# A change to a kernel

A Trainium2 kernel in raw Bass. Each change is traced through the code before it is run; then its result is given, and at the end why.

## The inputs

From the reference program:

~~~python
kernel_name = 'mk_vit_tower_cls_d2_tok_img768_r4_31c7b2'
~~~

The reference program's inputs, by name, type and shape:

~~~text
x: float32 [32, 3, 128, 128]
cls_tok: float32 [1, 1, 192]
L0_tok_a1_n1g: float32 [147]
L0_tok_a1_n1b: float32 [147]
L0_tok_a1_kqvw: float32 [147, 192]
L0_tok_a1_kqvb: float32 [192]
L0_tok_a1_projw: float32 [64, 64]
L0_tok_a1_projb: float32 [64]
L0_tok_a1_n2g: float32 [64]
L0_tok_a1_n2b: float32 [64]
L0_tok_a1_w1: float32 [64, 64]
L0_tok_a1_b1: float32 [64]
L0_tok_a1_w2: float32 [64, 64]
L0_tok_a1_b2: float32 [64]
L0_tok_a1_w: float32 [32, 64]
L0_tok_a2_n1g: float32 [576]
L0_tok_a2_n1b: float32 [576]
L0_tok_a2_kqvw: float32 [576, 192]
L0_tok_a2_kqvb: float32 [192]
L0_tok_a2_projw: float32 [64, 64]
L0_tok_a2_projb: float32 [64]
L0_tok_a2_n2g: float32 [64]
L0_tok_a2_n2b: float32 [64]
L0_tok_a2_w1: float32 [64, 64]
L0_tok_a2_b1: float32 [64]
L0_tok_a2_w2: float32 [64, 64]
L0_tok_a2_b2: float32 [64]
L0_tok_a2_w: float32 [32, 64]
L0_tok_proj_w: float32 [576, 192]
L0_tok_proj_b: float32 [192]
L0_attn_QW_w: float32 [192, 192]
L0_attn_QW_b: float32 [192]
L0_attn_KW_w: float32 [192, 192]
L0_attn_KW_b: float32 [192]
L0_attn_VW_w: float32 [192, 192]
L0_attn_VW_b: float32 [192]
L0_attn_OW_w: float32 [192, 192]
L0_attn_OW_b: float32 [192]
L0_ffn_ln1_g: float32 [192]
L0_ffn_ln1_b: float32 [192]
L0_ffn_qkv_w: float32 [576, 192]
L0_ffn_proj_w: float32 [192, 192]
L0_ffn_proj_b: float32 [192]
L0_ffn_ln2_g: float32 [192]
L0_ffn_ln2_b: float32 [192]
L0_ffn_gate_w: float32 [8, 192]
L0_ffn_gate_b: float32 [8]
L0_ffn_w1: float32 [8, 768, 192]
L0_ffn_b1: float32 [8, 768]
L0_ffn_w2: float32 [8, 192, 768]
L0_ffn_b2: float32 [8, 192]
L1_attn_A_w1: float32 [192, 384]
L1_attn_A_b1: float32 [384]
L1_attn_A_w2: float32 [384, 16]
L1_attn_A_b2: float32 [16]
L1_attn_B_w1: float32 [192, 384]
L1_attn_B_b1: float32 [384]
L1_attn_B_w2: float32 [384, 16]
L1_attn_B_b2: float32 [16]
L1_attn_C_w1: float32 [192, 384]
L1_attn_C_b1: float32 [384]
L1_attn_C_w2: float32 [384, 16]
L1_attn_C_b2: float32 [16]
L1_attn_d_w1: float32 [192, 192]
L1_attn_d_b1: float32 [192]
L1_attn_d_w2: float32 [192, 192]
L1_attn_d_b2: float32 [192]
L1_attn_D_param: float32 [192]
L1_attn_log_dt: float32 [192]
L1_ffn_Wg: float32 [8, 192]
L1_ffn_bg: float32 [8]
L1_ffn_W1: float32 [8, 469, 192]
L1_ffn_W2: float32 [8, 469, 192]
L1_ffn_W3: float32 [8, 192, 469]
~~~

## The kernel

This version passes the check below. Parts that the changes do not touch are left out, as marked.

~~~python
from contextlib import ExitStack
import concourse.bass as bass
from concourse import mybir
from concourse.alu_op_type import AluOpType as ALU
ACT = mybir.ActivationFunctionType
F32 = mybir.dt.float32
I32, U32 = mybir.dt.int32, mybir.dt.uint32
AX_X = mybir.AxisListType.X
PARTS = 128
BANK = 512
IMAGES, CHANNELS, SIDE = 32, 3, 128
EMB, FEATS = 64, 32
# ... lines 13 to 15 left out
def spread(ap, axis, n):
    shape = list(ap.shape)
    return ap.unsqueeze(axis).broadcast_to(shape[:axis] + [n] + shape[axis:])
def wait(eng, sem, n):
    if not isinstance(n, int) or n > 0:
        eng.wait_ge(sem, n)
# ... lines 22 to 24 left out
    def sbuf(self, name, shape, dtype=F32):
        return self.ctx.enter_context(self.nc.sbuf_tensor(f"{self.name}_{name}", shape, dtype))
# ... lines 27 to 33 left out
    nc.gpsimd.affine_select(out=ident[:], in_=ident[:], compare_op=ALU.not_equal, fill=1.0, base=0,
                            pattern=[[-1, PARTS]], channel_multiplier=1).then_inc(done, 1)
# ... lines 36 to 64 left out
def performer(nc, name, src, dst, w, first, image=None):
    quads = 2 if first else 1
    tiles = 4 * quads
    steps = IMAGES if first else IMAGES // 2
# ... lines 69 to 72 left out
    rem = dim - 126
    taps = 9
    early = 1 if first else 2
    COLS = 256
    with ExitStack() as ctx:
        st = Stage(nc, ctx, name)
        ps = st.psum()
        ident = st.sbuf("ident", [PARTS, PARTS])
        W = st.sbuf("W", [PARTS, len(ktiles), COLS])
        Wrem = st.sbuf("Wrem", [PARTS, 4, COLS]) if first else None
        projw1 = st.sbuf("projw1", [EMB + 1, EMB + 1])
        w1 = st.sbuf("w1", [PARTS, PARTS])
        w2 = st.sbuf("w2", [PARTS, PARTS])
        b1 = st.sbuf("b1", [PARTS, 1])
        b2 = st.sbuf("b2", [PARTS, EMB])
        projb = st.sbuf("projb", [PARTS, EMB])
        mask = st.sbuf("mask", [PARTS, 4])
        mhalf = st.sbuf("mhalf", [PARTS, 8])
        epst = st.sbuf("eps", [PARTS, 8])
        X = [st.sbuf(f"X{p}", [PARTS, 21, 35] if first else [PARTS, 4, dim]) for p in range(2)]
# ... lines 93 to 99 left out
                sp.sem_inc(s["load"], 1)
                wait(sp, s["tail"], 2 * (i - 1))
            sp.sem_inc(s["load"], 1)
# ... lines 103 to 255 left out
        hT = st.sbuf("hT", [PARTS, quads if first else nkt, BANK])
        RQ = st.sbuf("RQ", [PARTS, BANK])
        sq = st.sbuf("sq", [PARTS, tiles, 2, EMB])
        xd = st.sbuf("xd", [PARTS, tiles, 2])
        v1 = st.sbuf("v1", [PARTS, tiles, EMB + 1])
        z = st.sbuf("z", [PARTS, 2, tiles, FEATS])
        kpq = st.sbuf("kpq", [PARTS, 2, tiles, FEATS])
        kvT = st.sbuf("kvT", [EMB + 1, 4, FEATS])
        BD = st.sbuf("BD", [PARTS, 4, EMB + 1])
        den = st.sbuf("den", [PARTS, tiles])
        rden = st.sbuf("rden", [PARTS, tiles])
        vp = st.sbuf("vp", [PARTS, tiles, EMB])
        y = st.sbuf("y", [PARTS, tiles, EMB])
        yb = st.sbuf("yb", [PARTS, tiles, EMB])
        stats2 = st.sbuf("stats2", [PARTS, tiles, 6])
        mv2 = st.sbuf("mv2", [PARTS, tiles, 2])
        rstd2 = st.sbuf("rstd2", [PARTS, tiles])
        yn = st.sbuf("yn", [PARTS, tiles, EMB])
        yT = st.sbuf("yT", [PARTS, tiles // 2, PARTS])
        G = st.sbuf("G", [PARTS, tiles // 2, PARTS])
        O = [st.sbuf(f"O{p}", [PARTS, tiles, EMB]) for p in range(2)]
        BDz = st.sbuf("BDz", [IMAGES, 33 * EMB])
        half = tiles // 2 * PARTS
# ... lines 279 to 282 left out
        def bank(b, n=BANK):
            return ps[:, b * BANK:b * BANK + n]
        TB = (0, 1) if first else (4, 5, 0, 4, 5)
        KQ = [ps[:, (2 + 2 * q) * BANK:(4 + 2 * q) * BANK].rearrange("p (t c) -> p t c", c=COLS) for q in range(quads)]
        KV, KP = ps[0:EMB + 1, 6 * BANK:6 * BANK + own * FEATS], ps[:, 6 * BANK + 64:6 * BANK + 64 + EMB + 1]
        NUM = [ps[:, 6 * BANK + 192:6 * BANK + 192 + 4 * (EMB + 1)].rearrange("p (t c) -> p t c", c=EMB + 1),
               ps[:, 7 * BANK:7 * BANK + 4 * (EMB + 1)].rearrange("p (t c) -> p t c", c=EMB + 1)]
# ... lines 290 to 293 left out
        def live(i):
            return 0 <= i < steps if isinstance(i, int) else True
        def schedule(eng, body):
            for t in range(6):
                body(t, t % 2)
            with eng.Fori(6, steps, 2) as t:
                body(t, 0)
                body(t + 1, 1)
            for t in range(steps, steps + 4):
                body(t, t % 2)
# ... lines 304 to 314 left out
            def store(i, p):
                sp.wait_ge(s["fin"], i + 1)
                sp.sem_inc(s["load"], 1)
                if first:
                    for ob in range(4):
                        sp.dma_start(dram(dst, i * pic + (33 + 1 + 8 * ob) * EMB, [(33 * EMB, 32), (1, 8 * EMB)]),
                                     O[p][32 * ob:32 * ob + 32, :, :]).then_inc(s["out%d" % p], 16)
                else:
                    for im in range(2):
                        for tl in range(2):
                            sp.dma_start(dram(dst, (2 * i + im) * pic + (17 * (1 + 8 * tl) + 1) * EMB,
                                              [(17 * EMB, 8), (EMB, 16), (1, EMB)]), O[p][:, 2 * im + tl, :]).then_inc(s["out%d" % p], 16)
# ... lines 327 to 346 left out
            def inverse_root(i, aggr, eps, done, mvt, out):
                pool.wait_ge(s[aggr], tiles * (i + 1))
                nc.gpsimd.tensor_tensor(out[:], mvt[:, :, 1], epst[:, 0:tiles], ALU.add).then_inc(s[eps], 1)
                pool.wait_ge(s[eps], i + 1)
                nc.gpsimd.tensor_tensor(out[:], out[:], mhalf[:, 0:tiles], ALU.pow).then_inc(s[done], 1)
# ... lines 352 to 361 left out
                    nc.gpsimd.tensor_tensor(yb[:], y[:], spread(b2[:], 1, tiles), ALU.add).then_inc(s["yb"], 1)
# ... lines 363 to 368 left out
                        nc.gpsimd.tensor_tensor(out, tail, spread(spread(mv[:, :, 0], 2, 3), 3, 7), ALU.subtract).then_inc(s["tail"], 1)
                        pool.wait_ge(s["tail"], 2 * t + 1)
                        nc.gpsimd.tensor_tensor(hR[:, :, 0:rem], hR[:, :, 0:rem], spread(rstd[:], 2, rem), ALU.mult).then_inc(s["tail"], 1)
# ... lines 372 to 385 left out
            def aggregate(i):
                for j in range(tiles):
                    nc.vector.bn_aggr(mv[:, j, :], stats[:, j, :, :].rearrange("p a b -> p (a b)")).then_inc(s["aggr"], 1)
# ... lines 389 to 395 left out
            def exponent(i, q):
                tl = slice(4 * q, 4 * q + 4)
                dve.wait_ge(s["sq"], quads * i + q + 1)
                nc.vector.reduce_sum(xd[:, tl, :], sq[:, tl, :, :], axis=AX_X).then_inc(s["xd"], 1)
                dve.wait_ge(s["xd"], quads * i + q + 1)
                wait(dve, s["exp"], i)
                dve.wait_ge(s["v"], quads * i + q + 1)
                nc.vector.tensor_tensor(z[:, :, tl, :].rearrange("p a t f -> p t a f"), KQ[q][:, :, 3 * EMB:COLS].rearrange("p t (a f) -> p t a f", a=2),
                                        spread(xd[:, tl, :], 3, FEATS), ALU.subtract).then_inc(s["z"], 1)
# ... lines 405 to 411 left out
                    nc.vector.tensor_scalar(den[:, 4 * q:4 * q + 4], NUM[q][:, :, EMB], 1e-8 * FEATS, None, ALU.add).then_inc(s["den"], 1)
# ... lines 413 to 425 left out
            def aggregate2(i):
                for j in range(tiles):
                    nc.vector.bn_aggr(mv2[:, j, :], stats2[:, j, :]).then_inc(s["aggr2"], 1)
            def normalise2(i):
                dve.wait_ge(s["rstd2"], i + 1)
                wait(dve, s["yt"], i)
                for j in range(tiles):
                    last = nc.vector.tensor_scalar(yn[:, j, :], y[:, j, :], mv2[:, j, 0:1], rstd2[:, j:j + 1], ALU.subtract, ALU.mult)
                last.then_inc(s["norm2"], 1)
            def finish(i, p):
                dve.wait_ge(s["m2"], i + 1)
                dve.wait_ge(s["yb"], i + 1)
                wait(dve, s["out%d" % p], twice(16 * out_dmas, i - 2, p))
                nc.vector.tensor_tensor(O[p][:].rearrange("p t e -> p (t e)"), bank(1, half), yb[:].rearrange("p t e -> p (t e)"),
                                        ALU.add).then_inc(s["fin"], 1)
# ... lines 441 to 448 left out
                    dve.wait_ge(s["stat2"], tiles * (l + 1))
                    dve.sem_inc(s["gate"], 1)
# ... lines 451 to 454 left out
                    dve.wait_ge(s["stat"], tiles * (t + 1))
                    dve.sem_inc(s["gate"], 1)
# ... lines 457 to 467 left out
        def _(act):
            def body(t, p):
# ... lines 470 to 482 left out
                def squares(q):
                    tl = slice(4 * q, 4 * q + 4)
                    act.wait_ge(s["kq"], quads * m + q + 1)
                    wait(act, s["xd"], quads * m)
                    nc.scalar.activation(sq[:, tl, :, :].rearrange("p t a e -> p t (a e)"), KQ[q][:, :, 0:2 * EMB], ACT.Square,
                                         scale=0.5 ** 0.5).then_inc(s["sq"], 1)
                    wait(act, s["kv"], m)
                    wait(act, s["vp"], m)
                    if isinstance(m, int) and m == 0:
                        act.wait_ge(s["ones"], 1)
                    nc.scalar.copy(v1[:, tl, 0:EMB], KQ[q][:, :, 2 * EMB:3 * EMB]).then_inc(s["v"], 1)
                if live(m) and quads == 2:
                    squares(0)
                if live(k):
                    act.wait_ge(s["kv"], k + 1)
                    kv = KV.rearrange("p (i f) -> p i f", f=FEATS)
# ... lines 499 to 512 left out
        def _(pe):
# ... lines 514 to 541 left out
            cuts = [[(0, 0), (0, 1), (0, 2), (0, 3)], [(1, 0), (1, 1)], [(1, 2)], [(1, 3)]] if quads == 2 else \
# ... lines 543 to 562 left out
            def body(t, p):
# ... lines 564 to 587 left out
                    nc.tensor.matmul(KP, kvT[:].rearrange("p r f -> p (r f)"), projw1[:], start=True, stop=True).then_inc(s["kp"], 1)
# ... lines 589 to 604 left out
                    nc.tensor.matmul(bank(0, half), w1[:], yT[:].rearrange("p t c -> p (t c)"), start=True, stop=True).then_inc(s["m1"], 1)
# ... lines 606 to 614 left out
                if live(l):
                    pe.wait_ge(s["gelu"], l + 1)
                    wait(pe, s["fin"], l)
                    for j in range(tiles // 2):
                        last = nc.tensor.matmul(bank(1)[:, PARTS * j:PARTS * j + PARTS], G[:, j, :], w2[:], start=True, stop=True)
                    last.then_inc(s["m2"], 1)
            schedule(pe, body)
def patches(nc, name, image, rows_c, dst, w):
    quads, tiles, steps = 2, 8, IMAGES
    KERN, MAIN, REM, SLOT = 147, 126, 21, 32
    COLS = 256
# ... lines 626 to 629 left out
    half = tiles // 2 * PARTS
    with ExitStack() as ctx:
        st = Stage(nc, ctx, name)
        ps = st.psum()
        ident = st.sbuf("ident", [PARTS, PARTS])
        W = st.sbuf("W", [PARTS, COLS])
        Wrem = st.sbuf("Wrem", [PARTS, COLS])
        projw1 = st.sbuf("projw1", [EMB + 1, EMB + 1])
        w1 = st.sbuf("w1", [PARTS, PARTS])
        w2 = st.sbuf("w2", [PARTS, PARTS])
        b1 = st.sbuf("b1", [PARTS, 1])
        b2 = st.sbuf("b2", [PARTS, EMB])
# ... lines 642 to 650 stand in the diff
        SPANS = ((2, 33), (0, 35), (0, 35), (0, 34))
        def copy(eng, i, p):
            eng.dma_start(dram(rows_c, i * IMG + 2 * LINE, [(SIDE, CHANNELS), (LINE, SIDE), (1, SIDE)]),
                          dram(image, i * (CHANNELS * SIDE * SIDE), [(SIDE * SIDE, CHANNELS), (SIDE, SIDE), (1, SIDE)])).then_inc(s["copied%d" % p], 16)
        def load(eng, i, p):
            wait(eng, s["norm"], i - 1)
            eng.sem_inc(s["load"], 1)
            eng.wait_ge(s["copied%d" % p], twice(16, i, p))
            eng.sem_inc(s["load"], 1)
            for ob, (x0, n) in enumerate(SPANS):
                eng.dma_start(X[p][32 * ob:32 * ob + 32, :, x0:x0 + n],
                              dram(rows_c, i * IMG + 32 * ob - 2 + x0, [(4 * LINE, 32), (SIDE, 21), (1, n)])).then_inc(s["x_in%d" % p], 16)
        with ExitStack() as ctx2:
            s2 = Stage(nc, ctx2, name + "_prep")
            s_w, s_v, s_id, s_ready, s_small, s_clear, s_mask, s_raw, s_gain, s_mean, s_wide, s_kq, s_kqs, s_feat, s_wb, s_b1, s_row, s_gb, s_pad = (
                s2.sem(n) for n in ("w", "v", "id", "ready", "small", "clear", "mask", "raw", "gain", "mean", "wide", "kq", "kqs", "feat", "wb", "b1", "row", "gb", "pad"))
            gb = s2.sbuf("gb", [2, KERN])
            gbp = s2.sbuf("gbp", [2, MAIN + PARTS])
# ... lines 669 to 791 left out
            def _(pe):
# ... lines 793 to 799 left out
                rem, main = ps[:, 0:3 * EMB], ps[0:MAIN, BANK:BANK + 3 * EMB]
# ... lines 801 to 812 left out
                nc.tensor.transpose(ps[:, 4 * BANK:4 * BANK + PARTS], Wrem[:, 0:2 * EMB], ident[:]).then_inc(s_kq, 1)
                pe.wait_ge(s_wb, 1)
                for n, rows in enumerate((MAIN, PARTS)):
                    pe.wait_ge(s_kqs, n + 1)
                    nc.tensor.matmul(ps[0:rows, (5 + n) * BANK:(5 + n) * BANK + 2 * FEATS], WT[:, n, 0:rows], WB[:], start=True, stop=True).then_inc(s_feat, 1)
                pe.wait_ge(s_small, 1)
                nc.tensor.matmul(ps[:, 7 * BANK:7 * BANK + 1], w1[:], n2b[:, 0:1], start=True, stop=True).then_inc(s_b1, 1)
                pe.wait_ge(s_row, 1)
                nc.tensor.matmul(ps[0:EMB + 1, 7 * BANK + PARTS:7 * BANK + PARTS + EMB], pbcol[:], projw1[0:EMB, 0:EMB], start=True, stop=True).then_inc(s_b1, 1)
                pe.wait_ge(s_mask, 3)
                pe.wait_ge(s_row, 3)
                nc.tensor.matmul(ps[:, 7 * BANK + 2 * PARTS:7 * BANK + 3 * PARTS], C64[:], w1[:], start=True, stop=True).then_inc(s_b1, 1)
        H = st.sbuf("H", [PARTS, tiles, MAIN])
        R = st.sbuf("R", [PARTS, tiles, SLOT])
        stats = st.sbuf("stats", [PARTS, tiles, 6])
        mv = st.sbuf("mv", [PARTS, tiles, 2])
        rstd = st.sbuf("rstd", [PARTS, tiles])
        hT = st.sbuf("hT", [PARTS, quads, BANK])
        RQ = st.sbuf("RQ", [PARTS, BANK])
        sq = st.sbuf("sq", [PARTS, tiles, 2, EMB])
        xd = st.sbuf("xd", [PARTS, tiles, 2])
        v1 = [st.sbuf(f"v1{p}", [PARTS, tiles, EMB + 1]) for p in range(2)]
# ... lines 835 to 841 stand in the diff
        yb = st.sbuf("yb", [PARTS, tiles, EMB])
        stats2 = st.sbuf("stats2", [PARTS, tiles, 6])
        mv2 = st.sbuf("mv2", [PARTS, tiles, 2])
        rstd2 = st.sbuf("rstd2", [PARTS, tiles])
        yn = st.sbuf("yn", [PARTS, tiles, EMB])
        yT = st.sbuf("yT", [PARTS, tiles // 2, PARTS])
        G = st.sbuf("G", [PARTS, tiles // 2, PARTS])
        O = [st.sbuf(f"O{p}", [PARTS, tiles, EMB]) for p in range(2)]
        BDz = st.sbuf("BDz", [IMAGES, 33 * EMB])
        def bank(b, n=BANK):
            return ps[:, b * BANK:b * BANK + n]
        KQ = [ps[:, (2 + 2 * q) * BANK:(4 + 2 * q) * BANK].rearrange("p (t c) -> p t c", c=COLS) for q in range(quads)]
# ... lines 854 to 875 stand in the diff
            pic = 33 * 33 * EMB
            def border():
                sp.wait_ge(s["zero"], 1)
                sp.dma_start(dram(dst, 0, [(pic, IMAGES), (1, 33 * EMB)]), BDz[:]).then_inc(s["border"], 16)
                sp.dma_start(dram(dst, 33 * EMB, [(pic, IMAGES), (33 * EMB, 32), (1, EMB)]),
                             BDz[:, 0:32 * EMB].rearrange("p (a b) -> p a b", b=EMB)).then_inc(s["border"], 16)
            def store(i, p):
                sp.wait_ge(s["fin"], i + 1)
                sp.sem_inc(s["load"], 1)
                for ob in range(4):
                    sp.dma_start(dram(dst, i * pic + (33 + 1 + 8 * ob) * EMB, [(33 * EMB, 32), (1, 8 * EMB)]),
                                 O[p][32 * ob:32 * ob + 32, :, :]).then_inc(s["out%d" % p], 16)
            def body(t, p):
                if live(t + 1) and not (isinstance(t, int) and t < EARLY - 1):
                    copy(sp, t + 1, 1 - p)
                if live(t) and not (isinstance(t, int) and t < EARLY):
# ... lines 892 to 900 stand in the diff
        @block.gpsimd
        def _(pool):
            nc.gpsimd.memset(R[:], 0.0).then_inc(s["ones"], 1)
            for p in range(2):
                nc.gpsimd.memset(v1[p][:, :, EMB:EMB + 1], 1.0).then_inc(s["ones"], 1)
# ... lines 906 to 911 stand in the diff
                pool.wait_ge(s[eps], i + 1)
# ... lines 913 to 957 stand in the diff
                    nc.vector.tensor_scalar(den[:, b, :], NUM[b][:, :, EMB], 1e-8 * FEATS, None, ALU.add).then_inc(s["den"], 1)
                dve.wait_ge(s["den"], 2 * (i + 1))
# ... lines 960 to 973 stand in the diff
                dve.wait_ge(s["rstd2"], i + 1)
                wait(dve, s["yt"], i)
                nc.vector.tensor_tensor(yn[:], y[:], spread(rstd2[:], 2, EMB), ALU.mult).then_inc(s["norm2"], 1)
            def finish(i, p):
                dve.wait_ge(s["m2"], i + 1)
                dve.wait_ge(s["yb"], i + 1)
                wait(dve, s["out%d" % p], twice(16 * OUT_DMAS, i - 2, p))
# ... lines 981 to 1160 stand in the diff
def project(nc, src, dst, w, b, cls):
    steps, dim, taps = IMAGES // 2, 576, 9
    ktiles = [(128 * k, 128) for k in range(4)] + [(512, 65)]
    with ExitStack() as ctx:
        st = Stage(nc, ctx, "proj")
        ps = st.psum()
        ident = st.sbuf("ident", [PARTS, PARTS])
        W = st.sbuf("W", [PARTS, 5, DIM])
        DEPTH = 4
        X = [st.sbuf(f"X{p}", [PARTS, dim + 1]) for p in range(DEPTH)]
        XT = st.sbuf("XT", [PARTS, 5, PARTS])
        O = [st.sbuf(f"O{p}", [PARTS, DIM]) for p in range(2)]
        s_w, s_id, s_ones, s_cls = st.sem("w"), st.sem("id"), st.sem("ones"), st.sem("cls")
# ... lines 1174 to 1178 left out
        def _(sp):
            sp.dma_start(dram(dst, 0, [(SEQ * DIM, IMAGES), (1, DIM)]), dram(cls, 0, [(0, IMAGES), (1, DIM)])).then_inc(s_cls, 16)
            for odd in range(2):
                p0, count = EMB * odd, taps // 2 + 1 - odd
                sp.dma_start(W[p0:p0 + EMB, 0:count, :], dram(w, odd * DIM, [(taps * DIM, EMB), (2 * DIM, count), (1, DIM)])).then_inc(s_w, 16)
            sp.dma_start(W[EMB:EMB + 1, 4, :], dram(b, 0, [(DIM, 1), (1, DIM)])).then_inc(s_w, 16)
            def load(i):
# ... lines 1186 to 1252 left out
HEADS = 12
def attention(nc, name, src, raw, rows, known, stats, w, second):
    HG = 6
    with ExitStack() as ctx:
        st = Stage(nc, ctx, name)
        ident = st.sbuf("ident", [PARTS, PARTS])
        WT = st.sbuf("WT", [HALF + 1, 2, 4, DIM])
        mask = st.sbuf("mask", [HALF, HG])
# ... lines 1261 to 1266 left out
        with ExitStack() as ctx2:
# ... lines 1268 to 1277 left out
            COLS, NCH, WB = 416, 5, 4
# ... lines 1279 to 1301 left out
            def _(pool):
# ... lines 1303 to 1305 left out
                nc.gpsimd.affine_select(out=mask[:], in_=mask[:], compare_op=ALU.is_ge, fill=0.0, base=0,
                                        pattern=[[-16, HG]], channel_multiplier=1).then_inc(s_mask, 1)
                pool.wait_ge(s_mask, 2)
                nc.gpsimd.affine_select(out=mask[:], in_=mask[:], compare_op=ALU.is_ge, fill=0.0, base=15,
                                        pattern=[[16, HG]], channel_multiplier=-1).then_inc(s_mask, 1)
# ... lines 1311 to 1385 left out
        with ExitStack() as ctx2:
            s2 = Stage(nc, ctx2, name + "_images")
            ps = s2.psum()
            PAIRS, MAIN, SLOTS = IMAGES // 2, SEQ - 1, HEADS
# ... lines 1390 to 1560 left out
STATE = 16
# ... lines 1562 to 1565 left out
    def __init__(self, nc, st, ps, src, rows, xT, ident, xn, affine=None, raw=None, known=None):
        self.nc, self.ps, self.src, self.rows, self.xT, self.ident, self.xn = nc, ps, src, rows, xT, ident, xn
# ... lines 1568 to 1574 left out
        self.loaded, self.gains, self.ident_done, self.consts, self.stat, self.moment, self.root, self.normed, self.in_psum, self.turned = (
            st.sem("norm_" + n) for n in ("loaded", "gains", "ident", "consts", "stat", "moment", "root", "normed", "in_psum", "turned"))
# ... lines 1577 to 1626 left out
    def copy(self, act):
        if self.affine:
            act.wait_ge(self.gains, 64)
        for n in range(self.COPIES):
            g, kb = n // 2, n % 2
            act.wait_ge(self.in_psum, n + 1)
            out = self.xT[0:HALF, kb, self.PER * TILE * g:self.PER * TILE * (g + 1)]
            got = self.ps[0:HALF, (1 + n % self.BANKS) * BANK:(1 + n % self.BANKS) * BANK + self.PER * TILE]
            if self.affine:
                self.nc.scalar.activation(out, got, ACT.Identity, scale=self.gb[:, 0, kb:kb + 1], bias=self.gb[:, 1, kb:kb + 1]).then_inc(self.turned, 1)
            else:
                self.nc.scalar.copy(out, got).then_inc(self.turned, 1)
def state_space(nc, name, rows, known, stats, gains, bandc, w):
# ... lines 1640 to 1643 left out
    COLS = IMAGES * SPAN
    HCOLS = COLS // 2
    NCH = DIM // 8
# ... lines 1647 to 1653 left out
    with ExitStack() as ctx:
        st = Stage(nc, ctx, name)
        ident = st.sbuf("ident", [PARTS, PARTS])
# ... lines 1657 to 1661 left out
        yT = st.sbuf("yT", [HALF, 2, TOKENS])
# ... lines 1663 to 1841 left out
        with ExitStack() as ctx2:
# ... lines 1843 to 1845 left out
            X = [s2.sbuf(f"X{p}", [PARTS, HCOLS]) for p in range(2)]
# ... lines 1847 to 1964 left out
    cut = hidden if gated else 384
# ... lines 1966 to 1969 left out
        st = Stage(nc, ctx, name)
# ... lines 1971 to 1974 left out
        ident = st.sbuf("ident", [PARTS, PARTS])
# ... lines 1976 to 2279 left out
            def live(i):
                return 0 <= i < ntiles if isinstance(i, int) else True
            def schedule(eng, body):
                for t in range(RING):
                    body(t, t)
                with eng.Fori(RING, ntiles - RING + 1, RING) as t:
                    for n in range(RING):
                        body(t + n, n)
                for t in range(ntiles, ntiles + 2):
                    body(t, t % RING)
# ... lines 2290 to 2437 left out
                def finish(k, n):
                    p = n % 2
                    if not gated:
                        e = expert(dve, k)
                    dve.wait_ge(s_l2, k + 1)
                    if not isinstance(k, int) or k >= 2:
                        dve.wait_ge(s_out[p], 16 * (k // 2) if isinstance(k, int) else (k - p) * 8)
                    if gated:
                        nc.vector.tensor_tensor(Y[p][:], made(p), X[n][:, DIM:2 * DIM], ALU.add).then_inc(s_y, 1)
                    else:
                        nc.vector.tensor_tensor(Y[p][:], made(p), B2[:, bass.ds(e, 1), :].rearrange("p a c -> p (a c)"), ALU.add).then_inc(s_y, 1)
# ... lines 2449 to 2514 left out
    first = {"w": {c: (a["L0_attn_" + c.upper() + "W_w"], 0) for c in "qkvo"}, "b": {c: a["L0_attn_" + c.upper() + "W_b"] for c in "qkvo"}}
# ... lines 2516 to 2550 left out
~~~

## The check

Each version is built for the chip and then run in the instruction-level simulator with its race detector on. The run must end, and the outputs must be finite and agree with the reference within bounds. A version can fail by a data race, a semaphore race, a deadlock, NaN or inf, wrong values, a read of memory that it has not written, or a refusal by the build. The simulator fills memory that was never written with NaN and refuses most reads of bytes that still belong to an earlier tile.

## Change 1, to the kernel above

~~~diff
--- before.py
+++ after.py
@@ -642,9 +642,10 @@
         mhalf = st.sbuf("mhalf", [PARTS, 8])
         epst = st.sbuf("eps", [PARTS, 8])
         X = [st.sbuf(f"X{p}", [PARTS, 21, 35]) for p in range(2)]
-        names = ("x_in0", "x_in1", "out0", "out1", "border", "stat", "aggr", "eps1", "rstd1", "norm", "trans", "tback", "rem", "kq", "sq", "v", "xd", "z", "exp",
-                 "kv", "kvs", "qt", "rq", "kp", "kps", "num", "den", "rden", "ymul", "y", "yb", "stat2", "aggr2",
-                 "eps2", "rstd2", "norm2", "yt", "yts", "m1", "gelu", "m2", "fin", "ones", "zero", "tail", "load", "gate", "edge", "tails", "copied0", "copied1")
+        names = ("x_in0", "x_in1", "out0", "out1", "copied0", "copied1", "border", "edge", "zero", "ones", "load", "gate",
+                 "stat", "aggr", "eps1", "rstd1", "tail", "norm", "tr", "tm0", "tm1", "rem", "th0", "th1", "tails", "kq0", "kq1",
+                 "sq0", "sq1", "v0", "v1", "xd0", "xd1", "z0", "z1", "exp", "kv", "kvs", "qt", "rq", "kp", "kps", "num", "den", "rden", "ymul", "y", "yb",
+                 "stat2", "aggr2", "eps2", "rstd2", "norm2", "yt", "yts", "m1", "gelu", "m2", "fin")
         s = {n: st.sem(n) for n in names}
         def twice(each, i, p):
             return each * (i - p + 2) // 2 if isinstance(i, int) else (i - p) * (each // 2) + each
@@ -835,7 +836,8 @@
         z = st.sbuf("z", [PARTS, 2, tiles, FEATS])
         kpq = st.sbuf("kpq", [PARTS, 2, tiles, FEATS])
         kvT = st.sbuf("kvT", [EMB + 1, 4, FEATS])
-        KPs = st.sbuf("KPs", [PARTS, EMB + 1])
+        BD = st.sbuf("BD", [PARTS, 4, EMB + 1])
+        mask = st.sbuf("mask", [PARTS, 4])
         den = st.sbuf("den", [PARTS, 2, 4])
         rden = st.sbuf("rden", [PARTS, 2, 4])
         y = st.sbuf("y", [PARTS, tiles, EMB])
@@ -854,22 +856,23 @@
         KV, KP = ps[0:EMB + 1, 6 * BANK:6 * BANK + FEATS], ps[:, 6 * BANK + 64:6 * BANK + 64 + EMB + 1]
         NUM = [ps[:, 6 * BANK + 192:6 * BANK + 192 + 4 * (EMB + 1)].rearrange("p (t c) -> p t c", c=EMB + 1),
                ps[:, 7 * BANK:7 * BANK + 4 * (EMB + 1)].rearrange("p (t c) -> p t c", c=EMB + 1)]
-        def every_other(t, b):
-            return t.rearrange("p (c b) e -> p b c e", b=2)[:, b]
         def window(p, j):
             return X[p][:, :, 4 * j:4 * j + 7]
         def windows(p, r0, n):
             return bass.AP(X[p][:].tensor, 35 * r0, [list(X[p][:].ap[0]), [4, tiles], [35, n], [1, 7]])
         def live(i):
             return 0 <= i < steps if isinstance(i, int) else True
-        def schedule(eng, body, end=steps):
-            for t in range(6):
+        def schedule(eng, body, lag, end=steps):
+            first = lag + 2 + lag % 2
+            for t in range(first):
                 body(t, t % 2)
-            with eng.Fori(6, end, 2) as t:
+            with eng.Fori(first, end, 2) as t:
                 body(t, 0)
                 body(t + 1, 1)
-            for t in range(end, steps + 4):
+            for t in range(end, steps + lag):
                 body(t, t % 2)
+        def upto(n):
+            return min(n, steps) if isinstance(n, int) else n
         block = ctx.enter_context(nc.Block())
         @block.sync
         def _(sp):
@@ -892,9 +895,9 @@
                     load(sp, t, p)
                 if isinstance(t, int) and t == 1:
                     border()
-                if live(t - 4):
-                    store(t - 4, p)
-            schedule(sp, body, steps - 2)
+                if live(t - 7):
+                    store(t - 7, 1 - p)
+            schedule(sp, body, 7, steps - 2)
             sp.wait_ge(s["border"], 32)
             for p in range(2):
                 sp.wait_ge(s["out%d" % p], 16 * OUT_DMAS * steps // 2)
@@ -906,6 +909,13 @@
             pool.wait_ge(s["ones"], 3)
             nc.gpsimd.memset(R[:, :, 0:1], 1.0).then_inc(s["ones"], 1)
             nc.gpsimd.memset(BDz[:], 0.0).then_inc(s["zero"], 1)
+            nc.gpsimd.memset(mask[:], 1.0).then_inc(s["ones"], 1)
+            pool.wait_ge(s["ones"], 5)
+            nc.gpsimd.affine_select(out=mask[:], in_=mask[:], compare_op=ALU.is_ge, fill=0.0, base=0,
+                                    pattern=[[-SLOT, 4]], channel_multiplier=1).then_inc(s["ones"], 1)
+            pool.wait_ge(s["ones"], 6)
+            nc.gpsimd.affine_select(out=mask[:], in_=mask[:], compare_op=ALU.is_ge, fill=0.0, base=SLOT - 1,
+                                    pattern=[[SLOT, 4]], channel_multiplier=-1).then_inc(s["ones"], 1)
             def inverse_root(i, aggr, eps, done, mvt, out):
                 pool.wait_ge(s[aggr], tiles * (i + 1))
                 nc.gpsimd.tensor_tensor(out[:], mvt[:, :, 1], epst[:], ALU.add).then_inc(s[eps], 1)
@@ -913,45 +923,51 @@
                 nc.gpsimd.tensor_tensor(out[:], out[:], mhalf[:], ALU.pow).then_inc(s[done], 1)
             def body(t, p):
                 l = t - 3
-                if live(l):
-                    inverse_root(l, "aggr2", "eps2", "rstd2", mv2, rstd2)
                 if live(t):
                     wait(pool, s["norm"], t)
                     inverse_root(t, "aggr", "eps1", "rstd1", mv, rstd)
                     pool.wait_ge(s["rstd1"], t + 1)
-                    wait(pool, s["trans"], 3 * t)
+                    wait(pool, s["tr"], t)
                     nc.gpsimd.tensor_tensor(R[:, :, 1:1 + REM].rearrange("p t (a b) -> p t a b", b=7), windows(p, 18, 3),
                                             spread(spread(rstd[:], 2, 3), 3, 7), ALU.mult).then_inc(s["tail"], 1)
+                    wait(pool, s["tm0"], t)
+                    wait(pool, s["tm1"], t)
                     nc.gpsimd.tensor_tensor(H[:].rearrange("p t (a b) -> p t a b", b=7), windows(p, 0, 18),
                                             spread(spread(rstd[:], 2, 18), 3, 7), ALU.mult).then_inc(s["norm"], 1)
                 if live(l):
+                    wait(pool, s["norm2"], l)
+                    inverse_root(l, "aggr2", "eps2", "rstd2", mv2, rstd2)
                     pool.wait_ge(s["y"], l + 1)
                     wait(pool, s["fin"], l)
                     nc.gpsimd.tensor_tensor(yb[:], y[:], spread(b2[:], 1, tiles), ALU.add).then_inc(s["yb"], 1)
-            schedule(pool, body)
+            schedule(pool, body, 3)
         @block.vector
         def _(dve):
+            dve.wait_ge(s["ones"], 7)
             def statistics(i, p):
-                wait(dve, s["eps1"], i)
+                wait(dve, s["aggr"], tiles * i)
                 dve.wait_ge(s["x_in%d" % p], twice(16 * IN_DMAS, i, p))
                 for j in range(tiles):
                     nc.vector.bn_stats(stats[:, j, :], window(p, j)).then_inc(s["stat"], 1)
             def aggregate(i):
+                dve.wait_ge(s["stat"], tiles * (i + 1))
+                wait(dve, s["eps1"], i)
+                dve.sem_inc(s["gate"], 1)
                 for j in range(tiles):
                     nc.vector.bn_aggr(mv[:, j, :], stats[:, j, :]).then_inc(s["aggr"], 1)
             def exponent(i, q):
                 tl = slice(4 * q, 4 * q + 4)
-                dve.wait_ge(s["sq"], quads * i + q + 1)
-                nc.vector.reduce_sum(xd[:, tl, :], sq[:, tl, :, :], axis=AX_X).then_inc(s["xd"], 1)
-                dve.wait_ge(s["xd"], quads * i + q + 1)
+                dve.wait_ge(s["sq%d" % q], i + 1)
+                nc.vector.reduce_sum(xd[:, tl, :], sq[:, tl, :, :], axis=AX_X).then_inc(s["xd%d" % q], 1)
+                dve.wait_ge(s["xd%d" % q], i + 1)
                 wait(dve, s["exp"], i)
-                dve.wait_ge(s["v"], quads * i + q + 1)
+                dve.wait_ge(s["v%d" % q], i + 1)
                 nc.vector.tensor_tensor(z[:, :, tl, :].rearrange("p a t f -> p t a f"), KQ[q][:, :, 3 * EMB:COLS].rearrange("p t (a f) -> p t a f", a=2),
-                                        spread(xd[:, tl, :], 3, FEATS), ALU.subtract).then_inc(s["z"], 1)
+                                        spread(xd[:, tl, :], 3, FEATS), ALU.subtract).then_inc(s["z%d" % q], 1)
             def keep_kp(i):
                 dve.wait_ge(s["kp"], i + 1)
                 wait(dve, s["num"], 2 * i)
-                nc.vector.tensor_copy(KPs[:], KP).then_inc(s["kps"], 1)
+                nc.vector.tensor_tensor(BD[:], spread(KP, 1, 4), spread(mask[:], 2, EMB + 1), ALU.mult).then_inc(s["kps"], 1)
             def attend(i, p):
                 dve.wait_ge(s["num"], 2 * (i + 1))
                 for b in range(2):
@@ -960,14 +976,18 @@
                 nc.vector.reciprocal(rden[:], den[:]).then_inc(s["rden"], 1)
                 dve.wait_ge(s["rden"], i + 1)
                 wait(dve, s["yb"], i)
+                wait(dve, s["norm2"], i)
                 for b in range(2):
-                    nc.vector.tensor_tensor(every_other(y[:], b), NUM[b][:, :, 0:EMB], spread(rden[:, b, :], 2, EMB), ALU.mult).then_inc(s["ymul"], 1)
+                    nc.vector.tensor_tensor(y[:, 4 * b:4 * b + 4, :], NUM[b][:, :, 0:EMB], spread(rden[:, b, :], 2, EMB), ALU.mult).then_inc(s["ymul"], 1)
                 dve.wait_ge(s["ymul"], 2 * (i + 1))
                 nc.vector.tensor_tensor(y[:], y[:], v1[p][:, :, 0:EMB], ALU.add).then_inc(s["y"], 1)
                 dve.wait_ge(s["y"], i + 1)
                 for j in range(tiles):
                     nc.vector.bn_stats(stats2[:, j, :], y[:, j, :]).then_inc(s["stat2"], 1)
             def aggregate2(i):
+                dve.wait_ge(s["stat2"], tiles * (i + 1))
+                wait(dve, s["eps2"], i)
+                dve.sem_inc(s["gate"], 1)
                 for j in range(tiles):
                     nc.vector.bn_aggr(mv2[:, j, :], stats2[:, j, :]).then_inc(s["aggr2"], 1)
             def normalise2(i):
@@ -981,180 +1001,190 @@
                 nc.vector.tensor_tensor(O[p][:].rearrange("p t e -> p (t e)"), bank(1, half), yb[:].rearrange("p t e -> p (t e)"),
                                         ALU.add).then_inc(s["fin"], 1)
             def body(t, p):
-                l = t - 3
-                if live(t - 2):
-                    exponent(t - 2, quads - 1)
+                if live(t - 6):
+                    finish(t - 6, p)
                 if live(t - 4):
-                    finish(t - 4, p)
-                if live(l):
-                    attend(l, 1 - p)
-                    dve.wait_ge(s["stat2"], tiles * (l + 1))
-                    dve.sem_inc(s["gate"], 1)
-                    aggregate2(l)
+                    keep_kp(t - 4)
+                if live(t - 1):
+                    aggregate(t - 1)
+                if live(t - 3):
+                    exponent(t - 3, 1)
+                if live(t - 4):
+                    attend(t - 4, p)
+                    aggregate2(t - 4)
                 if live(t):
                     statistics(t, p)
-                    dve.wait_ge(s["stat"], tiles * (t + 1))
-                    dve.sem_inc(s["gate"], 1)
-                    aggregate(t)
-                if live(l):
-                    normalise2(l)
-                if live(t - 1):
-                    exponent(t - 1, 0)
+                if live(t - 4):
+                    normalise2(t - 4)
                 if live(t - 2):
-                    keep_kp(t - 2)
-            schedule(dve, body)
+                    exponent(t - 2, 0)
+            schedule(dve, body, 6)
         @block.scalar
         def _(act):
+            def squares(i, q):
+                tl = slice(4 * q, 4 * q + 4)
+                act.wait_ge(s["kq%d" % q], i + 1)
+                wait(act, s["xd%d" % q], i)
+                nc.scalar.activation(sq[:, tl, :, :].rearrange("p t a e -> p t (a e)"), KQ[q][:, :, 0:2 * EMB], ACT.Square,
+                                     scale=0.5 ** 0.5).then_inc(s["sq%d" % q], 1)
+            def values(i, q, p):
+                tl = slice(4 * q, 4 * q + 4)
+                act.wait_ge(s["kq%d" % q], i + 1)
+                wait(act, s["y"], i - 1)
+                if isinstance(i, int) and i == 0:
+                    act.wait_ge(s["ones"], 3)
+                nc.scalar.copy(v1[p][:, tl, 0:EMB], KQ[q][:, :, 2 * EMB:3 * EMB]).then_inc(s["v%d" % q], 1)
             def body(t, p):
-                m, k, l = t - 1, t - 2, t - 3
+                m, k, l, n = t - 1, t - 2, t - 3, t - 4
+                if live(n):
+                    act.wait_ge(s["m1"], n + 1)
+                    wait(act, s["m2"], n)
+                    nc.scalar.activation(G[:].rearrange("p t c -> p (t c)"), bank(0, half), ACT.Gelu, bias=b1[:, 0:1]).then_inc(s["gelu"], 1)
                 if live(m):
-                    act.wait_ge(s["trans"], 3 * m + 1)
-                    nc.scalar.copy(RQ[:, 0:256], bank(3)[:, 0:256]).then_inc(s["rem"], 1)
-                    for q in range(quads):
-                        act.wait_ge(s["trans"], 3 * m + 2 + q)
-                        nc.scalar.copy(hT[0:MAIN, q, :], ps[0:MAIN, q * BANK:(q + 1) * BANK]).then_inc(s["tback"], 1)
-                if live(k):
-                    act.wait_ge(s["z"], quads * (k + 1))
-                    wait(act, s["qt"], k)
-                    nc.scalar.activation(kpq[:].rearrange("p a t f -> p (a t f)"), z[:].rearrange("p a t f -> p (a t f)"), ACT.Exp).then_inc(s["exp"], 1)
-                def squares(q):
-                    tl = slice(4 * q, 4 * q + 4)
-                    act.wait_ge(s["kq"], quads * m + q + 1)
-                    wait(act, s["xd"], quads * m)
-                    nc.scalar.activation(sq[:, tl, :, :].rearrange("p t a e -> p t (a e)"), KQ[q][:, :, 0:2 * EMB], ACT.Square,
-                                         scale=0.5 ** 0.5).then_inc(s["sq"], 1)
-                    wait(act, s["y"], m - 1)
-                    if isinstance(m, int) and m == 0:
-                        act.wait_ge(s["ones"], 3)
-                    nc.scalar.copy(v1[1 - p][:, tl, 0:EMB], KQ[q][:, :, 2 * EMB:3 * EMB]).then_inc(s["v"], 1)
-                if live(m):
-                    squares(0)
+                    values(m, 0, 1 - p)
+                    squares(m, 0)
                 if live(k):
                     act.wait_ge(s["kv"], k + 1)
+                    wait(act, s["kp"], k)
                     nc.scalar.copy(kvT[:], spread(KV, 1, 4)).then_inc(s["kvs"], 1)
-                if live(k):
                     act.wait_ge(s["qt"], k + 1)
+                    wait(act, s["num"], 2 * k)
                     nc.scalar.copy(RQ[:, 256:256 + PARTS * quads], bank(7)[:, 256:256 + PARTS * quads]).then_inc(s["rq"], 1)
+                if live(m):
+                    squares(m, 1)
+                    values(m, 1, 1 - p)
                 if live(l):
                     act.wait_ge(s["yt"], l + 1)
+                    wait(act, s["m1"], l)
                     nc.scalar.copy(yT[:].rearrange("p t c -> p (t c)"), bank(7, half)).then_inc(s["yts"], 1)
-                if live(l):
-                    act.wait_ge(s["m1"], l + 1)
-                    nc.scalar.activation(G[:].rearrange("p t c -> p (t c)"), bank(0, half), ACT.Gelu, bias=b1[:, 0:1]).then_inc(s["gelu"], 1)
+                if live(t):
+                    for q in range(quads):
+                        act.wait_ge(s["tm%d" % q], t + 1)
+                        wait(act, s["kq%d" % q], t)
+                        nc.scalar.copy(hT[0:MAIN, q, :], ps[0:MAIN, q * BANK:(q + 1) * BANK]).then_inc(s["th%d" % q], 1)
+                    act.wait_ge(s["tr"], t + 1)
+                    nc.scalar.copy(RQ[:, 0:256], bank(3)[:, 0:256]).then_inc(s["rem"], 1)
                 if live(m):
-                    squares(1)
-            schedule(act, body)
+                    act.wait_ge(s["z0"], m + 1)
+                    act.wait_ge(s["z1"], m + 1)
+                    wait(act, s["kv"], m)
+                    wait(act, s["qt"], m)
+                    nc.scalar.activation(kpq[:].rearrange("p a t f -> p (a t f)"), z[:].rearrange("p a t f -> p (a t f)"), ACT.Exp).then_inc(s["exp"], 1)
+            schedule(act, body, 4)
         @block.tensor
         def _(pe):
-            def turn_tail(m):
-                pe.wait_ge(s["tail"], m + 1)
-                if isinstance(m, int) and m == 0:
+            def turn_tail(i):
+                pe.wait_ge(s["tail"], i + 1)
+                if isinstance(i, int) and i == 0:
                     pe.wait_ge(s["ones"], 4)
-                if not isinstance(m, int) or m >= 1:
-                    pe.wait_ge(s["z"], 2 * m - 1)
-                    pe.wait_ge(s["v"], 2 * m - 1)
+                wait(pe, s["z0"], i)
                 for h in range(quads):
                     last = nc.tensor.transpose(bank(3)[:, PARTS * h:PARTS * h + PARTS],
                                                R[:, 4 * h:4 * h + 4, :].rearrange("p t c -> p (t c)"), ident[:])
-                last.then_inc(s["trans"], 1)
-            def turn_main(m, q):
+                last.then_inc(s["tr"], 1)
+            def turn_main(i, q):
+                pe.wait_ge(s["norm"], i + 1)
                 if q == 0:
-                    pe.wait_ge(s["norm"], m + 1)
-                    wait(pe, s["gelu"], m - 2)
-                    wait(pe, s["tback"], quads * m)
+                    wait(pe, s["gelu"], i - 3)
                 else:
-                    wait(pe, s["fin"], m - 2)
+                    wait(pe, s["fin"], i - 3)
                 for j in range(4):
                     last = nc.tensor.transpose(ps[0:MAIN, q * BANK + PARTS * j:q * BANK + PARTS * j + PARTS], H[:, 4 * q + j, :], ident[:])
-                last.then_inc(s["trans"], 1)
-            sets = [((0, 0), (0, 2), (1, 1), (1, 3)), ((0, 1), (0, 3), (1, 0), (1, 2))]
-            def matmul_tails(m, odd):
-                if odd == 0:
-                    pe.wait_ge(s["rem"], m + 1)
-                    wait(pe, s["z"], quads * m)
-                    wait(pe, s["v"], quads * m)
-                else:
-                    pe.wait_ge(s["tails"], m + 1)
-                for q, r in sets[odd]:
+                last.then_inc(s["tm%d" % q], 1)
+            def add_tails(i, tiles_):
+                for q, r in tiles_:
                     last = nc.tensor.matmul(KQ[q][:, r, :], RQ[SLOT * r:SLOT * r + SLOT, PARTS * q:PARTS * q + PARTS],
-                                     Wrem[SLOT * r:SLOT * r + SLOT, :], start=True, stop=False)
-                if odd == 0:
-                    last.then_inc(s["tails"], 1)
-            cuts = [sets[0], sets[1][0:2], sets[1][2:3], sets[1][3:4]]
-            def matmuls(m, cut):
-                for q, j in cuts[cut]:
-                    if cut == 0:
-                        pe.wait_ge(s["tback"], quads * m + q + 1)
+                                            Wrem[SLOT * r:SLOT * r + SLOT, :], start=True, stop=False)
+                return last
+            def add_mains(i, tiles_):
+                for q, j in tiles_:
                     last = nc.tensor.matmul(KQ[q][:, j, :], hT[0:MAIN, q, PARTS * j:PARTS * j + PARTS], W[0:MAIN, :], start=False, stop=True)
-                    if cut in (1, 3) and (q, j) == cuts[cut][-1]:
-                        last.then_inc(s["kq"], 1)
-            def numerators(k, first):
-                if first:
-                    pe.wait_ge(s["kps"], k + 1)
-                    pe.wait_ge(s["rq"], k + 1)
-                else:
-                    pe.wait_ge(s["num"], 2 * k + 1)
-                for j in (0, 1, 4, 5) if first else (2, 3, 6, 7):
-                    q, r = divmod(j, 4)
-                    last = nc.tensor.matmul(NUM[j % 2][:, j // 2, :], RQ[SLOT * r:SLOT * r + SLOT, 256 + PARTS * q:256 + PARTS * q + PARTS],
-                                            KPs[SLOT * r:SLOT * r + SLOT, :], start=True, stop=True)
-                last.then_inc(s["num"], 1)
+                return last
+            def first_half(i):
+                pe.wait_ge(s["rem"], i + 1)
+                wait(pe, s["z0"], i)
+                wait(pe, s["z1"], i)
+                add_tails(i, ((0, 0), (0, 2), (1, 1), (1, 3))).then_inc(s["tails"], 1)
+                pe.wait_ge(s["th0"], i + 1)
+                pe.wait_ge(s["th1"], i + 1)
+                add_mains(i, ((0, 0), (0, 2), (1, 1), (1, 3)))
+            def second_half(i):
+                pe.wait_ge(s["tails"], i + 1)
+                add_tails(i, ((0, 1), (0, 3), (1, 0), (1, 2)))
+                add_mains(i, ((0, 1), (0, 3))).then_inc(s["kq0"], 1)
+            def last_mains(i):
+                add_mains(i, ((1, 2), (1, 0))).then_inc(s["kq1"], 1)
+            def keys_values(i, p):
+                pe.wait_ge(s["exp"], i + 1)
+                wait(pe, s["ymul"], 2 * i - 1)
+                for j in range(tiles):
+                    last = nc.tensor.matmul(KV, v1[p][:, j, :], kpq[:, 0, j, :], start=(j == 0), stop=(j == tiles - 1))
+                last.then_inc(s["kv"], 1)
+            def turn_queries(i):
+                pe.wait_ge(s["exp"], i + 1)
+                wait(pe, s["ymul"], 2 * i)
+                for q in range(quads):
+                    last = nc.tensor.transpose(bank(7)[:, 256 + PARTS * q:256 + PARTS * q + PARTS],
+                                               kpq[:, 1, 4 * q:4 * q + 4, :].rearrange("p t f -> p (t f)"), ident[:])
+                last.then_inc(s["qt"], 1)
+            def project_keys(i):
+                pe.wait_ge(s["kvs"], i + 1)
+                nc.tensor.matmul(KP, kvT[:].rearrange("p r f -> p (r f)"), projw1[:], start=True, stop=True).then_inc(s["kp"], 1)
+            def numerators(i):
+                pe.wait_ge(s["kps"], i + 1)
+                pe.wait_ge(s["rq"], i + 1)
+                wait(pe, s["yts"], i)
+                for q in range(quads):
+                    nc.tensor.matmul(NUM[q].rearrange("p t c -> p (t c)"), RQ[:, 256 + PARTS * q:256 + PARTS * q + PARTS], BD[:].rearrange("p r c -> p (r c)"),
+                                     start=True, stop=True).then_inc(s["num"], 1)
+            def turn_y(i):
+                pe.wait_ge(s["norm2"], i + 1)
+                pe.wait_ge(s["rq"], upto(i + 2))
+                for j in range(tiles // 2):
+                    last = nc.tensor.transpose(bank(7)[:, PARTS * j:PARTS * j + PARTS],
+                                               yn[:, 2 * j:2 * j + 2, :].rearrange("p t e -> p (t e)"), ident[:])
+                last.then_inc(s["yt"], 1)
+            def mlp1(i):
+                pe.wait_ge(s["yts"], i + 1)
+                pe.wait_ge(s["th0"], upto(i + 4))
+                if isinstance(i, int):
+                    wait(pe, s["gelu"], i)
+                nc.tensor.matmul(bank(0, half), w1[:], yT[:].rearrange("p t c -> p (t c)"), start=True, stop=True).then_inc(s["m1"], 1)
+            def mlp2(i):
+                pe.wait_ge(s["gelu"], i + 1)
+                pe.wait_ge(s["th1"], upto(i + 4))
+                if isinstance(i, int):
+                    wait(pe, s["fin"], i)
+                for j in range(tiles // 2):
+                    last = nc.tensor.matmul(bank(1)[:, PARTS * j:PARTS * j + PARTS], G[:, j, :], w2[:], start=True, stop=True)
+                last.then_inc(s["m2"], 1)
             def body(t, p):
-                m, k, l = t - 1, t - 2, t - 3
-                if live(m):
-                    turn_tail(m)
-                    turn_main(m, 0)
-                    turn_main(m, 1)
-                    matmul_tails(m, 0)
-                    matmuls(m, 0)
-                if live(k):
-                    pe.wait_ge(s["exp"], k + 1)
-                    wait(pe, s["ymul"], quads * (k - 1) + 1 if not isinstance(k, int) or k >= 1 else 0)
-                    for j in range(tiles):
-                        last = nc.tensor.matmul(KV, v1[p][:, j, :], kpq[:, 0, j, :], start=(j == 0), stop=(j == tiles - 1))
-                    last.then_inc(s["kv"], 1)
-                if live(k):
-                    wait(pe, s["ymul"], quads * (l + 1))
-                    for q in range(quads):
-                        last = nc.tensor.transpose(bank(7)[:, 256 + PARTS * q:256 + PARTS * q + PARTS],
-                                                   kpq[:, 1, 4 * q:4 * q + 4, :].rearrange("p t f -> p (t f)"), ident[:])
-                    last.then_inc(s["qt"], 1)
-                if live(m):
-                    matmul_tails(m, 1)
-                    matmuls(m, 1)
-                if live(k):
-                    pe.wait_ge(s["kvs"], k + 1)
-                    nc.tensor.matmul(KP, kvT[:].rearrange("p r f -> p (r f)"), projw1[:], start=True, stop=True).then_inc(s["kp"], 1)
-                if live(l):
-                    pe.wait_ge(s["norm2"], l + 1)
-                    if live(k):
-                        pe.wait_ge(s["rq"], k + 1)
-                    else:
-                        wait(pe, s["ymul"], quads * (l + 1))
-                    for j in range(tiles // 2):
-                        last = nc.tensor.transpose(bank(7)[:, PARTS * j:PARTS * j + PARTS],
-                                                   yn[:, 2 * j:2 * j + 2, :].rearrange("p t e -> p (t e)"), ident[:])
-                    last.then_inc(s["yt"], 1)
-                if live(m):
-                    matmuls(m, 2)
-                if live(l):
-                    pe.wait_ge(s["yts"], l + 1)
-                    if live(m):
-                        pe.wait_ge(s["tback"], quads * (m + 1))
-                    nc.tensor.matmul(bank(0, half), w1[:], yT[:].rearrange("p t c -> p (t c)"), start=True, stop=True).then_inc(s["m1"], 1)
-                if live(k):
-                    numerators(k, True)
-                if live(m):
-                    matmuls(m, 3)
-                if live(k):
-                    numerators(k, False)
-                if live(l):
-                    pe.wait_ge(s["gelu"], l + 1)
-                    wait(pe, s["fin"], l)
-                    for j in range(tiles // 2):
-                        last = nc.tensor.matmul(bank(1)[:, PARTS * j:PARTS * j + PARTS], G[:, j, :], w2[:], start=True, stop=True)
-                    last.then_inc(s["m2"], 1)
-            schedule(pe, body)
+                if live(t - 5):
+                    mlp2(t - 5)
+                if live(t - 4):
+                    turn_y(t - 4)
+                if live(t - 3):
+                    project_keys(t - 3)
+                if live(t - 1):
+                    turn_tail(t - 1)
+                    turn_main(t - 1, 1)
+                if live(t - 3):
+                    numerators(t - 3)
+                if live(t - 4):
+                    mlp1(t - 4)
+                if live(t - 1):
+                    first_half(t - 1)
+                if live(t - 2):
+                    keys_values(t - 2, p)
+                if live(t - 1):
+                    second_half(t - 1)
+                if live(t):
+                    turn_main(t, 0)
+                if live(t - 2):
+                    turn_queries(t - 2)
+                if live(t - 1):
+                    last_mains(t - 1)
+            schedule(pe, body, 5)
 DIM, SEQ, HALF = 192, 65, 96
 TOKENS = IMAGES * SEQ
 TILE, NTILE = 104, 20
~~~

### Trace

1. The hunks in order.
 - Semaphore list: `trans`, `tback`, `kq`, `sq`, `v`, `xd`, `z` become `tr`, `tm0/1`, `th0/1` and per-q names.
 - SBUF: `KPs` goes; `BD` [128,4,65] and `mask` [128,4] arrive.
 - `schedule` takes a lag; `upto` is new and `every_other` goes.
 - SP: stores lag by 7.
 - Pool: mask built through `ones` 5 to 7; `inverse_root` for l moves later; H and R waits are split.
 - DVE: `keep_kp` writes BD, `y` is in plain tile order, bodies are re-lagged up to 6.
 - ACT: squares and values separated, hT copied in body t, Gelu at lag 4.
 - PE: body rewritten with lags 0 to 5. Banks: 0/1 turn and MLP, 2-5 KQ, 6 KV/KP/NUM[0], 7 NUM[1], queries and y.

2. Loop bounds. `first = lag + 2 + lag % 2` gives SP 10, Pool 6, DVE 8, ACT 6, PE 8, all even. SP runs Fori 10..29 and then 30..38: `copy(t+1)` reaches 31 at t=30, and `store(t-7)` reaches 31 at t=38. PE ends at 36 with `mlp2(31)`, DVE at 37 with `finish(31)`, ACT at 35, Pool at 34. In every loop the smallest lagged index is at least 2, so `live` returning True is right. Semaphores number 12+15+21+11 = 59, against 51 before; even with the 19 prep ones this is below the 256 on the core, of which some are reserved. SBUF grows by 1040-260+16 = 796 bytes, a small growth.

3. Parities. `store(t-7, 1-p)`, `finish(t-6, p)`, `attend(t-4, p)`, `values(t-1, q, 1-p)` and `keys_values(t-2, p)` all match image parity. `finish` for images 0 and 1 computes `twice(..., -2, 0)` = 0 and `twice(..., -1, 1)` = 0, both skipped.

4. Block-diagonal numerator. `kvT` repeats (r,f), so KP row 32r+f is the same for every r. The mask keeps p-32r>=0 and 31+32r-p>=0. `BD` therefore has only block r in column group r, and RQ columns for q hold (r,f) by token. The matmul yields 4*65 = 260 columns for tiles 4q+r, NUM[0] at 192..451 of bank 6 and NUM[1] at 0..259 of bank 7, each in one bank. `y[:, 4*b:4*b+4, :]` uses that order. The DVE op has one PSUM input and one SBUF input, which is legal.

5. Is mask complete before use? Pool waits 5 and 6 between in-place steps, and DVE begins with `dve.wait_ge(s["ones"], 7)`. PE still waits `ones` 4 for R. The mask memset is the fifth increment and is not gated on the fourth: could it satisfy that wait early? Both are Pool instructions in one queue, and each core takes its share in order, so all eight cores finish the fifth only after the fourth. Tail production also requires `aggr`, hence DVE past `ones` 7. Closed.

6. Bank 6. `keys_values(i)` waits `ymul` 2i-1, the read of NUM[0] for i-1. ACT's KV read ends before `project_keys` (`kvs`). Does `project_keys(t-3)` write bank 6 while DVE reads NUM[0] of t-4? `turn_y(t-4)` precedes it in the body and waits `norm2` t-3, which follows attend(t-4) through `rstd2`. `numerators` waits `kps`, so KP is read by then. BD reuse waits `num` 2i.

7. Bank 7. NUM[1] overlaps the query area at columns 256..259. `turn_queries(i)` waits `ymul` 2i; `numerators(i)` waits `rq` i+1 and `yts` i. `turn_y(t-4)` waits `rq` t-2, image t-3, the last queries turned. In the drain at t=35, `upto(33)` is 32, which is reachable. ACT's and DVE's reads are separated by these same waits.

8. Banks 0 and 1. `mlp1(t-4)` waits `th0` t, so the hT copy of t-1 is done. The Gelu read of t-5 was waited by `turn_main(t-1,0)` at `gelu` t-4. Then `turn_main(t,0)` waits `gelu` t-3, image t-4. For bank 1, `mlp2(t-5)` waits `th1` t-1, image t-2, and `turn_main(t-1,1)` waits `fin` t-4, image t-5. The drain has no turns, but its integer waits on `gelu` and `fin` replace them.

9. KQ banks. `turn_tail(t-1)` writes bank 3 after `z0` t-1; z0 itself waited `sq0` (through `xd0`) and `v0`. Bank 2 is covered likewise, and `z1` covers 4/5. The first tails put rows 0,2,1,3 into banks 2,3,4,5 and their mains follow at once. The second tails start groups in the same banks only after those groups closed, so the Trainium skill's warning that `first_mm` clears a bank's bits does no harm. At most one group is open per bank; row tiles of one set lie in different banks, and `tails` separates the sets. `kq0` follows every bank 2/3 main; `last_mains` touches 4/5 only.

10. SBUF reuse. H waits `tm0` and `tm1`; R waits `tr`; hT waits `kq0/1`. RQ 0..255 is rewritten after `tr(t)`, issued behind the previous tails, with both previous `kq` counts waited. RQ 256.. waits `num` 2k. v1 of i waits `y` i-1, image i-2, which lies behind its kv matmuls. kpq waits `kv` and `qt`; kvT waits `kp`; yT waits `m1`; G waits `m2`. y waits `yb` and `norm2`; rstd2 waits `norm2`; mv and mv2 wait `eps1` and `eps2`; stats waits `aggr`. xd's old reader is ordered through z, PE, kq and sq.

11. Deadlock at a middle trip. ACT t-1 ends waiting z1(t-2), from DVE t+1. That DVE body first needs m2(t-5), kp(t-3) and stat(t). The first two come from the top of PE t, needing gelu(t-5), rq(t-3) and kvs(t-3), all earlier in ACT t-1, plus norm2(t-4) from DVE t. ACT t-1 also needs tm1(t-1) from PE t, which waits fin(t-5), the first work of DVE t+1; no cycle. PE t `turn_queries(t-2)` waits attend(t-3), in DVE t+1 after z1(t-2), whose squares are in ACT t-1. Pool t-1 waits fin(t-5) only after giving norm(t-1) and rstd2(t-4).

12. First trip: PE 0 waits norm(0), Pool 0 waits aggr(0), DVE gives it in body 1 after body 0's statistics and load(1), which needs no norm. DVE 1 then needs nothing from PE. SP's store(t-7) waits fin from DVE t-1, and load(t) waits norm(t-2). All advance. In the drain, DVE 37 `finish(31)` needs PE 36 and ACT 35, both scheduled.

13. Weighing. No fault was found. The riskiest new access is `project_keys` writing bank 6 beside the DVE read of the previous NUM[0]; it is closed by `pe.wait_ge(s["norm2"], i + 1)` in `turn_y`, issued just before. The next is the bank 7 overlap, closed by `rq`, `yts` and `ymul`. The forecast is a pass, with some doubt left for the long wait web.

Verdict before the run: it passes the check (chance of passing: 85 in 100).

### Result

The version passed the check. It also gave the right result on a Trainium2 chip.

## Why change 1 passed

A near version failed with a data race:

~~~text
PsumBankConflict: PSUM bank conflict (core 0): PE WRITE(a1_psum) and the earlier DVE READ(a1_psum) both use PSUM bank 1, partitions 0-31, and nothing orders them: the earlier instruction is DVE instruction #1475 and engine PE is only synchronized with DVE instructions through #1474.
Prior Instruction I-1499 : DVE TensorTensor wait:S[a1_out0]>=960 out=[dt.float32@a1_O0_set:[[512, 128], [1, 512]]] in=[dt.float32@a1_psum_set+512:[[4096, 128], [1, 512]], dt.float32@a1_yb_set:[[512, 128], [1, 512]]] op=AluOpType.add  update:S[a1_fin]++1
[cut]
~~~

From that version to this one:

~~~diff
--- before.py
+++ after.py
@@ -1148,8 +1148,12 @@
                 pe.wait_ge(s["yts"], i + 1)
                 pe.wait_ge(s["th0"], upto(i + 4))
+                if isinstance(i, int):
+                    wait(pe, s["gelu"], i)
                 nc.tensor.matmul(bank(0, half), w1[:], yT[:].rearrange("p t c -> p (t c)"), start=True, stop=True).then_inc(s["m1"], 1)
             def mlp2(i):
                 pe.wait_ge(s["gelu"], i + 1)
                 pe.wait_ge(s["th1"], upto(i + 4))
+                if isinstance(i, int):
+                    wait(pe, s["fin"], i)
                 for j in range(tiles // 2):
                     last = nc.tensor.matmul(bank(1)[:, PARTS * j:PARTS * j + PARTS], G[:, j, :], w2[:], start=True, stop=True)
~~~

The easiest place to break was bank 1 in the drain. `mlp2(i)` overwrites the bank that `finish(i-1)` reads on DVE.

At a middle trip, `turn_main(t-1, 1)` in the previous PE body carries `wait(pe, s["fin"], i - 3)`, which covers that read. Its last call is at t=32.

After that, `numerators(i+1)`, issued one PE body before `mlp2(i)`, waits for `kps`. DVE gives it in the body that starts with `finish(i-1)`. This cover lasts to `mlp2(30)`. For `mlp2(31)` there is no image 32, and `turn_y(31)` orders PE only through `normalise2(31)`. In PE's drain, `if isinstance(i, int): wait(pe, s["fin"], i)` closes it with `fin` at 31.

The near version's message fits: `a1_out0>=960` gives 32*i = 960, so the read is `finish(30)`. PE was synchronized only through #1474, likely `normalise2(31)`. The PE writer is not named, but is likely `mlp2(31)`.

The rule comes from the message and the Trainium skill's PSUM page: two engines on one bank and quadrant must be ordered.

The added `gelu` wait is redundant in the drain, since `mlp2(t - 5)` already waits for that count before `mlp1(t - 4)`.

The trace in hindsight. The forecast was right. Step 8 decided it: the integer `fin` wait protects bank 1 in the drain. It did not show that only `mlp2(31)` depends on it, and step 13 ranked bank 6 as riskier.

Step 8 is false in "The drain has no turns": PE's drain starts at t=32, where `turn_main(31, 1)` still runs.

Step 12 is false in "after body 0's statistics and load(1)": in DVE body 1, `aggregate(0)` comes before `statistics(1)` and needs only load(0).

The pass settles the open doubt about the wait web in the simulator, and the chip run gave the right result.

To carry over. When a software pipeline is re-lagged, check each PSUM bank's reuse in the drain up to the last image, where waits carried by later images' steps no longer exist.
